# A change to a kernel

A Trainium2 kernel in raw Bass. Each change is traced through the code before it is run; then its result is given, and at the end why.

## The inputs

From the reference program:

~~~python
kernel_name = 'mk_decoder_postln_d4_seqx_r8_b44de6'
~~~

The reference program's inputs, by name, type and shape:

~~~text
x: float32 [4, 512, 128]
ctx_1024: float32 [4, 77, 128]
mask_1x1xSxS2_ik0: int32 [1, 1, 512, 77]
L0_attn_Wq: float32 [128, 128]
L0_attn_bq: float32 [128]
L0_attn_Wk: float32 [128, 128]
L0_attn_bk: float32 [128]
L0_attn_Wv: float32 [128, 128]
L0_attn_bv: float32 [128]
L0_attn_Wo: float32 [128, 128]
L0_attn_bo: float32 [128]
L0_xattn_Wk1: float32 [16, 128, 8]
L0_xattn_Wv1: float32 [16, 128, 8]
L0_xattn_Wq1: float32 [16, 128, 8]
L0_xattn_Wo1: float32 [128, 128]
L0_xattn_bo1: float32 [128]
L0_xattn_Wk2: float32 [16, 128, 8]
L0_xattn_Wv2: float32 [16, 128, 8]
L0_xattn_Wq2: float32 [16, 128, 8]
L0_xattn_Wo2: float32 [128, 128]
L0_xattn_bo2: float32 [128]
L0_xattn_Wf: float32 [128, 128]
L0_xattn_bf: float32 [128]
L0_xattn_g1: float32 [128]
L0_xattn_b1: float32 [128]
L0_xattn_g2: float32 [128]
L0_xattn_b2: float32 [128]
L0_xattn_g3: float32 [128]
L0_xattn_b3: float32 [128]
L0_ffn_w_int8: int32 [128, 128]
L0_ffn_weight_scale: float32 []
L0_ffn_bias: float32 [128]
L1_attn_Wq: float32 [128, 128]
L1_attn_bq: float32 [128]
L1_attn_Wk: float32 [128, 128]
L1_attn_bk: float32 [128]
L1_attn_Wv: float32 [128, 128]
L1_attn_bv: float32 [128]
L1_attn_Wo: float32 [128, 128]
L1_attn_bo: float32 [128]
L1_xattn_Wq: float32 [128, 128]
L1_xattn_bq: float32 [128]
L1_xattn_Wk: float32 [128, 128]
L1_xattn_bk: float32 [128]
L1_xattn_Wv: float32 [128, 128]
L1_xattn_bv: float32 [128]
L1_xattn_Wo: float32 [128, 128]
L1_xattn_bo: float32 [128]
L1_ffn_Wr: float32 [128, 8]
L1_ffn_br: float32 [8]
L1_ffn_W1: float32 [8, 128, 512]
L1_ffn_b1: float32 [8, 512]
L1_ffn_W2: float32 [8, 512, 128]
L1_ffn_b2: float32 [8, 128]
L2_attn_encoder_hidden_states: float32 [1, 256, 128]
L2_attn_scorer_logits: float32 [1, 256]
L2_attn_ln1_g: float32 [128]
L2_attn_ln1_b: float32 [128]
L2_attn_c_attn_w: float32 [128, 384]
L2_attn_c_attn_b: float32 [384]
L2_attn_attn_proj_w: float32 [128, 128]
L2_attn_attn_proj_b: float32 [128]
L2_attn_lnx_g: float32 [128]
L2_attn_lnx_b: float32 [128]
L2_attn_q_attn_w: float32 [128, 128]
L2_attn_q_attn_b: float32 [128]
L2_attn_x_kv_w: float32 [128, 256]
L2_attn_x_kv_b: float32 [256]
L2_attn_x_proj_w: float32 [128, 128]
L2_attn_x_proj_b: float32 [128]
L2_attn_ln2_g: float32 [128]
L2_attn_ln2_b: float32 [128]
L2_attn_fc_w: float32 [128, 512]
L2_attn_fc_b: float32 [512]
L2_attn_mlp_proj_w: float32 [512, 128]
L2_attn_mlp_proj_b: float32 [128]
L2_xattn_Wq: float32 [128, 128]
L2_xattn_bq: float32 [128]
L2_xattn_Wk: float32 [128, 128]
L2_xattn_bk: float32 [128]
L2_xattn_Wv: float32 [128, 128]
L2_xattn_bv: float32 [128]
L2_xattn_Wo: float32 [128, 128]
L2_xattn_bo: float32 [128]
L2_ffn_Wr: float32 [128, 16]
L2_ffn_br: float32 [16]
L2_ffn_W1: float32 [16, 128, 512]
L2_ffn_b1: float32 [16, 512]
L2_ffn_W2: float32 [16, 512, 128]
L2_ffn_b2: float32 [16, 128]
L3_attn_in_proj_weight: float32 [3072, 128]
L3_attn_in_proj_bias: float32 [3072]
L3_attn_out_proj_weight: float32 [128, 1024]
L3_attn_out_proj_bias: float32 [128]
L3_xattn_Wq: float32 [128, 128]
L3_xattn_bq: float32 [128]
L3_xattn_Wk: float32 [128, 128]
L3_xattn_bk: float32 [128]
L3_xattn_Wv: float32 [128, 128]
L3_xattn_bv: float32 [128]
L3_xattn_Wo: float32 [128, 128]
L3_xattn_bo: float32 [128]
L3_ffn_ws1: float32 [128, 128]
L3_ffn_bs1: float32 [128]
L3_ffn_ws2: float32 [128, 128]
L3_ffn_bs2: float32 [128]
L3_ffn_We1: float32 [31, 128, 128]
L3_ffn_Be1: float32 [31, 128]
L3_ffn_We2: float32 [31, 128, 128]
L3_ffn_Be2: float32 [31, 128]
L3_ffn_Wr: float32 [128, 31]
L3_ffn_br: float32 [31]
~~~

## The kernel

This version passes the check below. Parts that the changes do not touch are left out, as marked.

~~~python
from contextlib import ExitStack
import numpy as np
import concourse.bass as bass
from concourse import mybir
F32 = mybir.dt.float32
BF16 = mybir.dt.bfloat16
I32 = mybir.dt.int32
ALU = mybir.AluOpType
ACT = mybir.ActivationFunctionType
AX_X = mybir.AxisListType.X
P = 128
B, S, D = 4, 512, 128
QT = S // P
U = 2
H, DH = 16, D // 16
SC = 77
SE = 256
NB = 6
R_BIAS = NB * DH
R_MAX = R_BIAS + 3
R_END = R_MAX + 2
HG = 4
MASKED = -(2.0 ** 100)
# ... lines 24 to 26 left out
LH, LD = 16, 64
LP = LH * LD
G3 = P // B
U3 = 4
BAND = [(kt, qt) for qt in range(QT) for kt in range(max(qt - 1, 0), min(qt + 2, QT))]
PACKED = (
# ... lines 33 to 44 left out
ROWS = (
# ... lines 46 to 50 left out
def offsets(names):
    at, out = 0, {}
    for name, width in names:
        out[name] = (at, width)
        at += width
    return out, at
PACK_AT, PACK_W = offsets(PACKED)
ROW_AT, ROW_W = offsets(ROWS)
def since(eng, sem, n):
    if n > 0:
        eng.wait_ge(sem, n)
class Own:
    def __init__(self, eng, sem):
        self.eng, self.sem, self.n = eng, sem, 0
    def mark(self, ins):
        ins.then_inc(self.sem, 1)
        self.n += 1
    def wait(self):
        since(self.eng, self.sem, self.n)
class Stage:
    def __init__(self, nc, *names):
        self.nc, self.names = nc, names
    def __enter__(self):
        self.ctx = ExitStack()
        self.sems = [self.ctx.enter_context(self.nc.semaphore(n)) for n in self.names]
        self.block_ctx = ExitStack()
        self.block = self.block_ctx.enter_context(self.nc.Block())
        return self.block, *self.sems
    def __exit__(self, *e):
        self.block_ctx.__exit__(*e)
        if e[0] is None:
            numbers = sorted(s.num for s in self.sems)
            starts = [n for n in numbers if n - 1 not in numbers]
            ends = [n for n in numbers if n + 1 not in numbers]
            for first, last in zip(starts, ends):
                self.nc.gpsimd.sem_clear(range(first, last + 1))
            self.nc.all_engine_barrier()
        self.ctx.__exit__(*e)
        return False
class Attention:
    def __init__(self, name, q, kv, nk, scale, post, masks=None, rope=False, bias=None, local=False,
# ... lines 92 to 95 left out
        self.kn = min(nk, P)
        self.kt = (nk + P - 1) // P
        causal = masks == "causal"
        self.keys_of = [(t + 1) * P if causal else nk for t in range(QT)]
        self.first_q = [k * P if causal else 0 for k in range(self.kt)]
        self.mb = 1 if self.kt == 1 else 2
        self.max_steps, self.exp_steps = [], []
        for t in range(QT):
            per = min(512 // self.keys_of[t], HG)
            banks = [[(t, j) for j in range(j0, j0 + per)] for j0 in range(0, HG, per)]
            self.max_steps += [banks[b:b + self.mb] for b in range(0, len(banks), self.mb)]
        for k in range(self.kt):
            per = 512 // (S - self.first_q[k])
            self.exp_steps += [(k, range(j0, j0 + per)) for j0 in range(0, HG, per)]
def build(nc, io):
    ctx = ExitStack()
    with ctx:
        def sb(name, shape, dt=F32):
            return ctx.enter_context(nc.sbuf_tensor(name, shape, dt))
        def ps(name, shape):
            return ctx.enter_context(nc.psum_tensor(name, shape, F32))
        pack = sb("pack", [P, PACK_W])
        rows = sb("rows", [1, ROW_W])
        def col(name, a=0, b=None):
            at, width = PACK_AT[name]
            return pack[:, at + a:at + (width if b is None else b)]
        def row(name):
            at, width = ROW_AT[name]
            return rows[0:1, at:at + width]
# ... lines 125 to 146 left out
        k_parts = sb("k_parts", [P, 3, S], BF16)
        values = sb("values", [P, U, QT, H, 32])
        o_raw = sb("o_raw", [P, S])
        probs = sb("probs", [P, 2, HG, S])
        maxima = sb("maxima", [P, 4, QT, HG])
        max_parts = sb("max_parts", [P, 2, QT, 2, HG], BF16)
# ... lines 153 to 173 left out
        psE = ps("psE", [P, 2, 512])
        psA = ps("psA", [P, 512])
        psB = ps("psB", [P, 512])
        psO = psM[:, 2:4, :]
        loads = ctx.enter_context(nc.semaphore("loads"))
        loads3 = ctx.enter_context(nc.semaphore("loads3"))
        with Stage(nc, "cast", "zeroed", "halves_cast", "rolled", "own") as (block, cast, zeroed, halves_cast, rolled, own):
            mask_q_i = probs[:, 0, 0, 0:QT * SC].bitcast(I32)
            mask_k_i = probs[0:SC, 0, 1, :].bitcast(I32)
            w_q8_i = probs[:, 0, 2, 0:D].bitcast(I32)
            @block.sync
            def _(sp):
# ... lines 186 to 204 left out
            def _(pool):
                nc.gpsimd.memset(zeros_bf[:], 0.0).then_inc(cast, 1)
                nc.gpsimd.memset(k_stack[:], 1.0).then_inc(cast, 1)
                nc.gpsimd.memset(q_stack[:], 1.0).then_inc(cast, 1)
                nc.gpsimd.memset(values[:], 1.0)
                nc.gpsimd.memset(gates[:], 1.0)
                nc.gpsimd.memset(ones[:], 1.0)
# ... lines 212 to 234 left out
        def inverse_root(me, y, v):
            n = v.shape[1]
            me.mark(nc.vector.tensor_scalar(y.bitcast(I32), v.bitcast(I32), -0.5, 1597463007.0, ALU.mult, ALU.add))
            me.wait()
            for _ in range(4):
                t = newton[:, 0:n]
                me.mark(nc.vector.scalar_tensor_tensor(out=t, in0=y, scalar=-0.5, in1=y, op0=ALU.mult, op1=ALU.mult))
                me.wait()
                me.mark(nc.vector.tensor_tensor(t, t, v, ALU.mult))
                me.wait()
                me.mark(nc.vector.scalar_tensor_tensor(out=y, in0=t, scalar=1.5, in1=y, op0=ALU.add, op1=ALU.mult))
                me.wait()
# ... lines 247 to 262 left out
        def turn(pe, out, src, n=QT):
            for t in range(n):
                last = nc.tensor.transpose(out[:, t * P:(t + 1) * P], src[:, t, :], ident)
            return last
        def tokens_out(pe, out, lhsT, rhs, bias):
            for t in range(QT):
                last = nc.tensor.matmul(out[:, t * P:t * P + rhs.shape[-1]], lhsT[:, t * P:(t + 1) * P], rhs,
                                        start=True, stop=bias is None)
                if bias is not None:
                    last = nc.tensor.matmul(out[:, t * P:t * P + rhs.shape[-1]], ones[0:1, :], bias,
                                            start=False, stop=True)
            return last
        def max_mask(c, t):
            if c.masks == "causal":
                return masks_bf, 0, t * P, P
            if c.masks == "tril2" and t < 2:
                return masks_bf, 2 * P, t * P, (2 - t) * P
            if c.masks == "given":
                return ctx_mask_q, t * SC, 0, SC
            return None
        def exp_mask(c, k):
            if c.masks == "causal":
                return masks_bf, P, 0, P
            if c.masks == "tril2":
                return masks_bf, (5 - k) * P, 0, (k + 1) * P
            if c.masks == "given":
                return ctx_mask_k, 0, 0, S
            return None
        def plan(c):
            at = []
            def put(time, *item):
                at.append((time, len(at), item))
            groups = U * HG
            slot = {True: 3.6, False: 10.6 if c.masks is None else 7.5}[c.kt == 1]
            n_max = [(step, b) for step, banks in enumerate(c.max_steps) for b in range(len(banks))]
            for s in range(groups + 2):
                if s < groups:
                    for i, (step, b) in enumerate(n_max):
                        put(slot * (s + (i + 0.5) / len(n_max)), "max", s, step, b)
                    put(slot * (s + 1.02), "split", s)
                    put(slot * (s + 1.25), "rows", s)
                    put(slot * (s + 3.6), "gather", s)
                if s >= 2:
                    for i in range(len(c.exp_steps)):
                        put(slot * (s + (i + 0.6) / len(c.exp_steps)), "exp", s - 2, i)
            for n in range(U):
                t0 = -1000.0 if n == 0 else max(0.1, slot * HG * n - 36.0)
                gap = 1.9
                for i, what in enumerate(("q", "k", "v", "rq", "rk") if c.rope else ("q", "k", "v")):
                    put(t0 + gap * i, what, n)
                put(t0 + gap, "bias_rows", n)
                if n == 0:
                    put(t0 + 20.0, "k_first")
                pace = min(0.9, (slot * HG * n - t0 - 3 * gap - 0.5) / (4 * NB))
                for i in range(2 * NB):
                    put(t0 + 3 * gap + pace * i, "q_move", n, i)
                    if n:
                        put(t0 + 3 * gap + pace * (i + 2 * NB), "k_move", n, i)
                done = slot * (HG * n + 6.6)
                put(done + 0.3, "local", n)
                put(done + 1.5, "turn", n)
                put(done + 3.5, "out", n)
                put(done + 14.5, "back", n)
            at.sort()
            order, waiting, last_exp = [], [], []
            for _, _, item in at:
                order.append(item)
                if item[0] != "exp":
                    continue
                g, i = item[1:]
                waiting = [(left - 1, g1, k1) for left, g1, k1 in waiting]
                k = c.exp_steps[i][0]
                if i + 1 == len(c.exp_steps) or c.exp_steps[i + 1][0] != k:
                    waiting.append((2, g, k))
                over = (g, i) == (groups - 1, len(c.exp_steps) - 1)
                while waiting and (over or waiting[0][0] == 0):
                    _, g1, k1 = waiting.pop(0)
                    order.append(("values", g1, k1))
                    if k1 == c.kt - 1:
                        order.append(("o_copy", g1))
            return order
        def attention(c):
            nk, kn, KT, name = c.nk, c.kn, c.kt, c.name
            NM, NE = len(c.max_steps), len(c.exp_steps)
            order = plan(c)
            banks_x = [psB] + ([psM[:, 2, :], psM[:, 3, :]] if c.mb == 1 else [])
            NX = len(banks_x)
            x_use = {}
            for item in order:
                if item[0] in ("q", "k", "v", "rq", "rk", "rows", "gather", "turn", "out", "back") or (
                        item[0] == "local" and c.local):
                    x_use[item[0:2]] = len(x_use)
            QD, KD = 2 * NB, 2 * NB
            k_extra = (2 * 3 if c.bias is not None else 2 if c.zero_bias_rows else 0)
            kd_of = 16 * (KD + k_extra)
            exps_of = [sum(1 for k1, _ in c.exp_steps if k1 <= k) for k in range(KT)]
            with Stage(nc, "max_scored", "max_taken", "exp_scored", "exp_taken", "pv_done", "x_full0", "x_full1",
                       "x_full2", "x_free0", "x_free1", "x_free2", "q_split", "k_split", "k_roped", "q_moved0",
                       "q_moved1", "k_moved0", "k_moved1", "max_split", "rows_moved0", "rows_moved1", "o_copied",
                       "out_ready", "own_dve", "own_pool") as (
                           block, max_scored, max_taken, exp_scored, exp_taken, pv_done, x_full0, x_full1,
                           x_full2, x_free0, x_free1, x_free2, q_split, k_split, k_roped, q_moved0,
                           q_moved1, k_moved0, k_moved1, max_split, rows_moved0, rows_moved1, o_copied,
                           out_ready, own_dve, own_pool):
                q_moved, k_moved = [q_moved0, q_moved1], [k_moved0, k_moved1]
                rows_moved = [rows_moved0, rows_moved1]
                x_full, x_free = [x_full0, x_full1, x_full2], [x_free0, x_free1, x_free2]
                def wait_full(eng, what, i):
                    n = x_use[what, i]
                    eng.wait_ge(x_full[n % NX], n // NX + 1)
                    return banks_x[n % NX], x_free[n % NX]
                def wait_freed(eng, what, i):
                    n = x_use[what, i]
                    eng.wait_ge(x_free[n % NX], n // NX + 1)
                def pair_of(g, j):
                    return HG * (g % 2) + j
                @block.tensor
                def _(pe):
                    def bank_x(what, i):
                        n = x_use[what, i]
                        since(pe, x_free[n % NX], n // NX)
                        return banks_x[n % NX], x_full[n % NX]
                    def add_mask(view, lo, mask, opens):
                        both, at, _, wide = mask
                        for half in range(2):
                            side = 0 if 64 * half == lo else 1
                            last = nc.tensor.matmul(view, ident_bf[lo:lo + 64, side, 0:view.shape[0]],
                                                    both[lo:lo + 64, side, at:at + wide].unsqueeze(1)
                                                    .to_broadcast([64, view.shape[1], wide]),
                                                    start=opens and half == 0, stop=not opens and half == 1)
                        return last
                    def masked_heads(out, n_heads, width, lo, mask, score):
                        view = out[:, 0:n_heads * width].rearrange("p (h k) -> p h k", h=n_heads)
                        whole = mask is not None and mask[3] == width
                        if whole:
                            add_mask(view, lo, mask, True)
                        for i in range(n_heads):
                            last = score(i, out[:, i * width:(i + 1) * width], not whole, mask is None or (whole and i == n_heads - 1))
                            if mask is not None and not whole:
                                last = add_mask(view[:, i:i + 1, mask[2]:mask[2] + mask[3]], lo, mask, False)
                        return last
                    for item in order:
                        task = item[0]
                        if task == "max":
                            s, step, b = item[1:]
                            u, g = divmod(s, HG)
                            lo = 64 * (g // 2)
                            if g == 0 and step == 0 and b == 0:
                                pe.wait_ge(q_moved[u], 16 * QD)
                                pe.wait_ge(k_moved[u], kd_of)
                            n = NM * s + step
                            if b == 0:
                                since(pe, max_taken, n - 1)
                            out = psM[:, c.mb * (n % 2) + b, :]
                            heads = c.max_steps[step][b]
                            t = heads[0][0]
                            keys, mask = c.keys_of[t], max_mask(c, t)
                            last = masked_heads(
                                out, len(heads), keys, lo, mask, lambda i, to, start, stop: nc.tensor.matmul(
                                    to, q_stack[lo:lo + R_MAX, u, pair_of(g, heads[i][1]), t * P:(t + 1) * P],
                                    k_stack[lo:lo + R_MAX, u, pair_of(g, heads[i][1]), 0:keys], start=start, stop=stop))
                            if b == len(c.max_steps[step]) - 1:
                                last.then_inc(max_scored, 1)
                        elif task == "exp":
                            s, i = item[1:]
                            u, g = divmod(s, HG)
                            lo = 64 * (g // 2)
                            if i == 0:
                                pe.wait_ge(rows_moved[s % 2], 32 * (s // 2 + 1))
                            n = NE * s + i
                            since(pe, exp_taken, n - 1)
                            k, heads = c.exp_steps[i]
                            q0 = c.first_q[k]
                            width, mask = S - q0, exp_mask(c, k)
                            out = psE[0:kn, n % 2, :]
                            last = masked_heads(
                                out, len(heads), width, lo, mask, lambda i, to, start, stop: nc.tensor.matmul(
                                    to, k_stack[lo:lo + R_END, u, pair_of(g, heads[i]), k * P:k * P + kn],
                                    q_stack[lo:lo + R_END, u, pair_of(g, heads[i]), q0:S], start=start, stop=stop))
                            last.then_inc(exp_scored, 1)
                        elif task == "values":
                            s, k = item[1:]
                            u, g = divmod(s, HG)
                            pe.wait_ge(exp_taken, NE * s + exps_of[k])
                            if k == 0:
                                since(pe, o_copied, s)
                                if g == 0:
                                    wait_freed(pe, "v", u)
                            q0 = c.first_q[k]
                            for j in range(HG):
                                h = 2 * pair_of(g, j) + g // 2
                                last = nc.tensor.matmul(psA[32 * j:32 * j + 32, q0:S], values[0:kn, u, k, h, :],
                                                        probs[0:kn, (KT * s + k) % 2, j, q0:S], start=k == 0,
                                                        stop=k == KT - 1, tile_position=(0, 32 * j))
                            last.then_inc(pv_done, 1)
                        elif task == "q":
                            i = item[1]
                            out, full = bank_x("q", i)
                            nc.tensor.matmul(out[:, :], col(f"{name}_wq"), c.q(i), start=True, stop=True).then_inc(full, 1)
                        elif task == "k":
                            i = item[1]
                            out, full = bank_x("k", i)
                            nc.tensor.matmul(out[:, 0:nk], col(f"{name}_wk"), c.kv(i), start=True, stop=True)\
                                .then_inc(full, 1)
                        elif task == "v":
                            i = item[1]
                            out, full = bank_x("v", i)
                            for k in range(KT):
                                has = f"{name}_bv" in ROW_AT
                                last = nc.tensor.matmul(out[0:kn, k * D:(k + 1) * D], c.kv(i)[:, k * P:k * P + kn],
                                                        col(f"{name}_wv"), start=True, stop=not has)
                                if has:
                                    last = nc.tensor.matmul(out[0:kn, k * D:(k + 1) * D], ones[0:1, 0:kn],
                                                            row(f"{name}_bv"), start=False, stop=True)
                            last.then_inc(full, 1)
                        elif task == "rq":
                            i = item[1]
                            wait_freed(pe, "q", i)
                            out, full = bank_x("rq", i)
                            nc.tensor.matmul(out[:, :], col("rot"), q_full, start=True, stop=True).then_inc(full, 1)
                        elif task == "rk":
                            i = item[1]
                            wait_freed(pe, "k", i)
                            out, full = bank_x("rk", i)
                            nc.tensor.matmul(out[:, :], col("rot"), k_full, start=True, stop=True).then_inc(full, 1)
                        elif task == "rows":
                            s = item[1]
                            pe.wait_ge(max_split, s + 1)
                            out, full = bank_x("rows", s)
                            out = out[0:2 * HG, :].bitcast(BF16)
                            for t in range(QT):
                                last = nc.tensor.transpose(out[:, t * P:(t + 1) * P],
                                                           max_parts[:, s % 2, t].rearrange("p a j -> p (a j)"),
                                                           ident_bf[:, 0, :])
                            last.then_inc(full, 1)
                        elif task == "gather":
                            s = item[1]
                            pe.wait_ge(o_copied, s + 1)
                            out, full = bank_x("gather", s)
                            turn(pe, out, o_raw[:].rearrange("p (t n) -> p t n", n=P)).then_inc(full, 1)
                        elif task == "local" and c.local:
                            i = item[1]
                            out, full = bank_x("local", i)
                            for t in range(QT):
                                kts = [k for k, q in BAND if q == t]
                                for k in kts:
                                    at = BAND.index((k, t)) * P
                                    last = nc.tensor.matmul(out[:, t * P:(t + 1) * P], col("band", at, at + P),
                                                            values[:, i, k, :, 0:DH], start=(k == kts[0]),
                                                            stop=(k == kts[-1]))
                            last.then_inc(full, 1)
                        elif task == "turn":
                            i = item[1]
                            if c.local:
                                wait_freed(pe, "local", i)
                            else:
                                wait_freed(pe, "gather", HG * i + HG - 1)
                            out, full = bank_x("turn", i)
# ... lines 521 to 531 left out
                def move_k(eng, n, i):
                    j, hb = divmod(i, 2)
                    lo = 64 * hb + DH * j
                    part = (0, 1, 2, 0, 1, 0)[j]
                    if i == 0:
                        eng.wait_ge(k_split, n + 1)
                    eng.dma_start(k_stack[lo:lo + DH, n, :, 0:nk], k_parts[64 * hb:64 * hb + 64, part, 0:nk])\
                        .then_inc(k_moved[n], 16)
                @block.scalar
                def _(act):
                    for item in order:
                        task = item[0]
                        if task == "k":
                            i = item[1]
                            src, free = wait_full(act, "k", i)
                            since(act, k_split, i)
                            bk = col(f"{name}_bk") if f"{name}_bk" in PACK_AT else 0.0
                            nc.scalar.activation(k_full[:, 0:nk], src[:, 0:nk], ACT.Identity, bias=bk).then_inc(free, 1)
                        elif task == "v":
                            i = item[1]
                            src, free = wait_full(act, "v", i)
                            nc.scalar.copy(values[0:kn, i, 0:KT, :, 0:DH],
                                           src[0:kn, 0:KT * D].rearrange("p (k h d) -> p k h d", k=KT, h=H))\
                                .then_inc(free, 1)
                        elif task == "k_first":
                            for i in range(KD):
                                move_k(act, 0, i)
                        elif task == "exp":
                            s, i = item[1:]
                            k, heads = c.exp_steps[i]
                            n, m = NE * s + i, KT * s + k
                            since(act, pv_done, m - 1)
                            act.wait_ge(exp_scored, n + 1)
                            q0 = c.first_q[k]
                            nc.scalar.activation(probs[0:kn, m % 2, heads[0]:heads[-1] + 1, q0:S],
                                                 psE[0:kn, n % 2, 0:len(heads) * (S - q0)].rearrange(
                                                     "p (h q) -> p h q", h=len(heads)), ACT.Exp).then_inc(exp_taken, 1)
                        elif task == "rows":
# ... lines 570 to 573 left out
                        elif task == "o_copy":
                            s = item[1]
                            act.wait_ge(pv_done, KT * (s + 1))
                            if s:
                                wait_full(act, "gather", s - 1)
                            nc.scalar.copy(o_raw[:], psA[:]).then_inc(o_copied, 1)
                        elif task == "turn":
                            i = item[1]
# ... lines 582 to 585 left out
                        elif task == "back":
                            i = item[1]
                            src, free = wait_full(act, "back", i)
                            if c.post.affine:
                                g, b = (col(v) for v in c.post.affine)
                                nc.scalar.activation(c.post.dest[:, i, :], src[:, :], ACT.Identity, bias=b, scale=g)\
                                    .then_inc(free, 1)
                            else:
                                nc.scalar.copy(c.post.dest[:, i, :], src[:, :]).then_inc(free, 1)
                def split_q(dve, me):
                    me.mark(nc.vector.tensor_copy(q_parts[:, 0, :], q_full))
                    me.wait()
                    me.mark(nc.vector.tensor_tensor(q_tmp, q_full, q_parts[:, 0, :], ALU.subtract))
                    me.wait()
                    me.mark(nc.vector.tensor_copy(q_parts[:, 1, :], q_tmp))
                    me.wait()
                    nc.vector.tensor_tensor(q_parts[:, 2, :], q_tmp, q_parts[:, 1, :], ALU.subtract).then_inc(q_split, 1)
                @block.vector
                def _(dve):
                    me = Own(dve, own_dve)
                    for item in order:
                        task = item[0]
                        if task == "q":
                            i = item[1]
                            src, free = wait_full(dve, "q", i)
                            bq = col(f"{name}_bq") if f"{name}_bq" in PACK_AT else 0.0
                            nc.vector.tensor_scalar(q_full, src[:, :], bq, c.scale, ALU.add, ALU.mult).then_inc(free, 1)
                            if c.rope:
# ... lines 614 to 662 left out
                        elif task == "gather":
                            s = item[1]
                            u, g = divmod(s, HG)
                            src, free = wait_full(dve, "gather", s)
                            if u and g == 0:
                                wait_freed(dve, "turn", u - 1)
                            sums = src[:, :].rearrange("p (t h e) -> p t h e", t=QT, h=HG)
# ... lines 670 to 676 left out
                            nc.vector.tensor_tensor(dest, sums[:, :, :, 0:DH],
                                                    share.unsqueeze(3).to_broadcast([P, QT, HG, DH]), ALU.mult)\
                                .then_inc(free, 1)
                        elif task == "local" and c.local:
                            i = item[1]
                            src, free = wait_full(dve, "local", i)
# ... lines 683 to 747 left out
        def flat(ap):
            return ap.rearrange("p t d -> p (t d)")
        class Post:
            def __init__(self, run, turned, dest, affine=None):
                self.run, self.turned, self.dest, self.affine = run, turned, dest, affine
        def add_norm(dve, me, u, y, free):
            me.mark(nc.vector.tensor_tensor(flat(yt[:, u]), flat(y), flat(xt[:, u]), ALU.add))
            me.wait()
            dve.sem_inc(free, 1)
            layer_norm(me, xt[:, u], yt[:, u], 1e-5)
        def relu_add_norm(dve, me, u, y, free):
            me.mark(nc.vector.scalar_tensor_tensor(out=flat(yt[:, u]), in0=flat(y), scalar=0.0, in1=flat(xt[:, u]),
                                                   op0=ALU.max, op1=ALU.add))
            me.wait()
            dve.sem_inc(free, 1)
            layer_norm(me, yt[:, u], yt[:, u], 1e-6)
        def gain_shift(me, out, g, b):
            for t in range(QT):
                me.mark(nc.vector.tensor_tensor(out[:, t, :], out[:, t, :], col(g), ALU.mult))
            me.wait()
            for t in range(QT):
                me.mark(nc.vector.tensor_tensor(out[:, t, :], out[:, t, :], col(b), ALU.add))
            me.wait()
        def twice_norm(dve, me, u, y, free):
            me.mark(nc.vector.tensor_scalar(flat(yt[:, u]), flat(y), 0.0, 2.0, ALU.max, ALU.mult))
            me.wait()
            dve.sem_inc(free, 1)
            layer_norm(me, yt[:, u], yt[:, u], 1e-6)
            gain_shift(me, yt[:, u], "g2", "b2")
        def inner_first(dve, me, u, y, free):
            me.mark(nc.vector.tensor_tensor(flat(hres[:, u]), flat(y), flat(xt[:, u]), ALU.add))
            me.wait()
            dve.sem_inc(free, 1)
            layer_norm(me, yt[:, u], hres[:, u], 1e-5)
        def inner_second(dve, me, u, y, free):
            me.mark(nc.vector.tensor_tensor(flat(hres[:, u]), flat(y), flat(hres[:, u]), ALU.add))
            me.wait()
            dve.sem_inc(free, 1)
            layer_norm(me, yt[:, u], hres[:, u], 1e-5)
        def turn_stage(src, dest, before=None, affine=None):
            with Stage(nc, "ready", "full", "free", "own") as (block, ready, full, free, own):
                @block.vector
                def _(dve):
                    me = Own(dve, own)
                    for u in range(U):
                        if before is not None:
                            before(me, u)
                        dve.sem_inc(ready, 1)
                @block.tensor
                def _(pe):
                    for u in range(U):
                        pe.wait_ge(ready, u + 1)
                        since(pe, free, u)
                        turn(pe, psA, src[:, u]).then_inc(full, 1)
                @block.scalar
                def _(act):
                    for u in range(U):
                        act.wait_ge(full, u + 1)
                        if affine:
                            g, b = (col(v) for v in affine)
                            nc.scalar.activation(dest[:, u, :], psA[:], ACT.Identity, bias=b, scale=g).then_inc(free, 1)
                        else:
                            nc.scalar.copy(dest[:, u, :], psA[:]).then_inc(free, 1)
        def linear_stage(inT, w, bias, after, before=None):
            with Stage(nc, "ready", "a_full", "a_free", "b_full", "b_free", "done", "own") as (
# ... lines 813 to 815 left out
                def _(dve):
                    me = Own(dve, own)
                    if before is not None:
                        for u in range(U):
                            before(me, u)
                            dve.sem_inc(ready, 1)
                    for u in range(U):
                        dve.wait_ge(b_full, u + 1)
                        after(dve, me, u, psB[:].rearrange("p (t d) -> p t d", d=D), b_free)
                        dve.sem_inc(done, 1)
                @block.tensor
                def _(pe):
                    if before is not None:
                        for u in range(U):
                            pe.wait_ge(ready, u + 1)
                            since(pe, a_free, u)
                            turn(pe, psA, yt[:, u]).then_inc(a_full, 1)
                    for u in range(U):
                        if before is not None:
# ... lines 835 to 837 left out
                    for u in range(U):
                        pe.wait_ge(done, u + 1)
                        since(pe, a_free, (turns - 1) * U + u)
                        turn(pe, psA, xt[:, u]).then_inc(a_full, 1)
                @block.scalar
                def _(act):
                    for n in range(turns * U):
                        act.wait_ge(a_full, n + 1)
                        dest = xT if n >= (turns - 1) * U else inT
                        nc.scalar.copy(dest[:, n % U, :], psA[:]).then_inc(a_free, 1)
        def l0x_tail(dve, me, u, y, free):
            me.mark(nc.vector.scalar_tensor_tensor(out=flat(yt[:, u]), in0=flat(y), scalar=0.0, in1=flat(yt[:, u]),
                                                   op0=ALU.max, op1=ALU.add))
            me.wait()
            dve.sem_inc(free, 1)
            layer_norm(me, yt[:, u], yt[:, u], 1e-6)
            gain_shift(me, yt[:, u], "g3", "b3")
            me.mark(nc.vector.tensor_tensor(flat(yt[:, u]), flat(yt[:, u]), flat(xt[:, u]), ALU.add))
            me.wait()
            layer_norm(me, xt[:, u], yt[:, u], 1e-5)
# ... lines 858 to 897 left out
        def mlp_stage():
            with Stage(nc, "h_full", "h_done", "y_full", "y_free", "x_done", "a_full", "own") as (
                    block, h_full, h_done, y_full, y_free, x_done, a_full, own):
                @block.tensor
                def _(pe):
# ... lines 903 to 917 left out
                    for u in range(U):
                        pe.wait_ge(x_done, 2 * u + 1)
                        turn(pe, psA, xt[:, u]).then_inc(a_full, 1)
                        pe.wait_ge(x_done, 2 * u + 2)
                @block.scalar
                def _(act):
                    for n in range(U * FT1):
                        u, f = divmod(n, FT1)
                        act.wait_ge(h_full, n + 1)
                        nc.scalar.activation(probs[:, u % 2, f, :], psE[:, n % 2, :], ACT.Gelu_apprx_tanh,
                                             bias=col("fc_b", f, f + 1)).then_inc(h_done, 1)
                    for u in range(U):
                        act.wait_ge(a_full, u + 1)
                        nc.scalar.copy(xT[:, u, :], psA[:]).then_inc(x_done, 1)
                @block.vector
                def _(dve):
# ... lines 934 to 949 left out
            def per_token(ap):
                return ap.unsqueeze(2).to_broadcast(wide)
# ... lines 952 to 986 left out
        def moe_stage(li, n_exp, n_routed, top, ft, func, weights, per_slot, store=None,
                      residuals=1):
            b1 = f"e{li}_b1"
            J = U * n_exp
            RING = 4
            only_act = func != ACT.Relu
            def hidden_bank(n):
                if only_act:
                    return psM[:, n % 2, :]
                return (psM if n % 2 == 0 else psE)[:, n // 2 % 2, :]
            with Stage(nc, "w_loaded0", "w_loaded1", "w_loaded2", "w_loaded3", "r_full", "r_max", "r_exp", "g_ready", "b_full", "b_free", "a_full", "a_free",
# ... lines 998 to 1001 left out
                def hidden_taken(eng, n):
                    if only_act:
                        since(eng, act_h, n)
                    else:
                        since(eng, act_h, (n + 1) // 2)
                        since(eng, dve_h, n // 2)
                @block.sync
                def _(sp):
                    for n in range(J // per_slot):
                        since(sp, down, per_slot * (n - RING + 1))
                        sp.dma_start(experts[:, n % RING, :], io[weights][n % (n_exp // per_slot)])\
                            .then_inc(w_loaded[n % RING], 16)
                    if store is not None:
                        for u in range(U):
                            sp.wait_ge(x_done, u + 1)
                            sp.dma_start(store(u), xt[:, u:u + 1]).then_inc(stored, 16)
                        sp.wait_ge(stored, 16 * U)
                def w_of(j, up, f):
                    at = (j % per_slot) * 2 * ft * P + (0 if up else ft * P) + f * P
                    return experts[:, j // per_slot % RING, at:at + P]
                @block.tensor
                def _(pe):
# ... lines 1024 to 1037 left out
                    def down_proj(j):
                        hidden_taken(pe, ft * (j + 1))
                        since(pe, taken, j - 1)
                        for t in range(QT):
                            for f in range(ft):
                                last = nc.tensor.matmul(psO[:, j % 2, t * P:(t + 1) * P],
                                                        probs[:, j % 2, f, t * P:(t + 1) * P], w_of(j, False, f),
                                                        start=f == 0, stop=f == ft - 1)
                        last.then_inc(down, 1)
# ... lines 1047 to 1068 left out
                    if store is None:
                        for u in range(U):
                            pe.wait_ge(x_done, u + 1)
                            since(pe, a_free, U + u)
                            turn(pe, psA, xt[:, u]).then_inc(a_full, 1)
                def hidden(eng, j, f):
                    u, n = j // n_exp, ft * j + f
                    e = j % n_exp
                    eng.wait_ge(h_full, n + 1)
                    if f < 2:
                        since(eng, down, j - 1)
                    return probs[:, j % 2, f, :], hidden_bank(n), col(b1, e * ft + f, e * ft + f + 1)
                @block.scalar
                def _(act):
                    for u in range(U):
# ... lines 1084 to 1086 left out
                        for e in range(n_exp):
# ... lines 1088 to 1092 left out
                            if e == 0:
                                act.wait_ge(a_full, u + 1)
                                nc.scalar.copy(gatesT[0:n_exp, u, :], psA[0:n_exp, :]).then_inc(a_free, 1)
                    if store is None:
                        for u in range(U):
                            act.wait_ge(a_full, U + u + 1)
                            nc.scalar.copy(xT[:, u, :], psA[:]).then_inc(a_free, 1)
                def gated(dve, me, j):
                    u, e = divmod(j, n_exp)
                    dve.wait_ge(down, j + 1)
                    me.wait()
                    for t in range(QT):
                        last = nc.vector.scalar_tensor_tensor(out=hres[:, u, t, :], in0=psO[:, j % 2, t * P:(t + 1) * P],
                                                              scalar=gates[:, u, t, e:e + 1], in1=hres[:, u, t, :],
                                                              op0=ALU.mult, op1=ALU.add)
                        me.mark(last)
                    me.wait()
                    dve.sem_inc(taken, 1)
# ... lines 1111 to 1113 left out
                    def hidden_of(j):
                        for f in range(ft):
                            if not only_act and (ft * j + f) % 2 == 1:
                                out, src, bias = hidden(dve, j, f)
                                nc.vector.tensor_scalar(out, src, bias, 0.0, ALU.add, ALU.max).then_inc(dve_h, 1)
# ... lines 1119 to 1142 left out
        def group_attention(first):
            HB = 4
            NG = LH // HB
# ... lines 1146 to 1158 left out
            with Stage(nc, "x_in", "x_out", "b_full", "b_free", "a_full", "a_free", "s_full", "s_free", "p_ready",
# ... lines 1160 to 1163 left out
                def _(sp):
                    for w in range(U3):
                        sp.dma_start(xg[:, w, :].rearrange("p (b n) -> p b n", b=B),
                                     x_all[:, :, bass.ds(first + w * G3, G3)]).then_inc(x_in, 16)
                    for w in range(U3):
                        sp.wait_ge(a_free, 4 * (w + 1))
                        sp.dma_start(x_all[:, :, bass.ds(first + w * G3, G3)],
                                     xg[:, w, :].rearrange("p (b n) -> p b n", b=B)).then_inc(x_out, 16)
                    sp.wait_ge(x_out, 16 * U3)
                @block.tensor
                def _(pe):
                    for w in range(U3):
                        pe.wait_ge(x_in, 16 * U3)
                        x_w = xg[:, w, :]
                        since(pe, a_free, 4 * w)
                        nc.tensor.transpose(psA[:, 0:P], x_w, ident).then_inc(a_full, 1)
                        for n in range(4):
                            since(pe, b_free, 7 * w + n)
# ... lines 1182 to 1192 left out
                        def scores(g):
                            m = NG * w + g
                            pe.wait_ge(b_free, 7 * w + 4)
                            since(pe, s_free, m - 1)
                            out = psM[:, m % 2, :]
                            nc.tensor.matmul(out, ident_bf[:, 0, :], same_bf[:], start=True, stop=False)
                            for j, h in enumerate(heads_of[g]):
                                lo = LD * (h % 2)
                                last = nc.tensor.matmul(out[:, j * P:(j + 1) * P], qT3[lo:lo + LD, h // 2, :],
                                                        kT3[lo:lo + LD, h // 2, :], start=False, stop=j == HB - 1)
                            last.then_inc(s_full, 1)
                        def turned(g):
                            m = NG * w + g
                            pe.wait_ge(p_ready, m + 1)
                            since(pe, t_free, m - 1)
                            for j in range(HB):
                                last = nc.tensor.transpose(psE[:, m % 2, j * P:(j + 1) * P],
                                                           p3[:, m % 2, j * P:(j + 1) * P], ident)
                            last.then_inc(t_full, 1)
                        def pv(g):
                            m = NG * w + g
                            pe.wait_ge(t_free, m + 1)
                            pe.wait_ge(b_free, 7 * w + 6)
                            since(pe, pv_free, m - 1)
                            for j, h in enumerate(heads_of[g]):
                                last = nc.tensor.matmul(psO[:, m % 2, j * (LD + 1):(j + 1) * (LD + 1)],
                                                        pT3[:, m % 2, j * P:(j + 1) * P], v3[:, h, :],
                                                        start=True, stop=True)
                            last.then_inc(pv_full, 1)
# ... lines 1222 to 1239 left out
                        pe.wait_ge(x_done, w + 1)
                        nc.tensor.transpose(psA[:, 0:P], new_t[:, w, :], ident).then_inc(a_full, 1)
                @block.scalar
                def _(act):
                    for w in range(U3):
                        act.wait_ge(a_full, 4 * w + 1)
                        nc.scalar.copy(xg_t[:, w, :], psA[:, 0:P]).then_inc(a_free, 1)
                        def exp(g):
                            m = NG * w + g
                            act.wait_ge(shifted, m + 1)
                            nc.scalar.activation(p3[:, m % 2, :], p3[:, m % 2, :], ACT.Exp, scale=LD ** -0.5)\
                                .then_inc(p_ready, 1)
                        def keys_first(g):
                            m = NG * w + g
                            act.wait_ge(t_full, m + 1)
                            since(act, pv_full, m - 1)
                            nc.scalar.copy(pT3[:, m % 2, :], psE[:, m % 2, :]).then_inc(t_free, 1)
# ... lines 1257 to 1261 left out
                        for n in range(2):
                            act.wait_ge(a_full, 4 * w + 2 + n)
                            if n == 0:
                                since(act, b_full, 7 * w)
                            nc.scalar.copy(oT3[:, n * 512:(n + 1) * 512], psA[:]).then_inc(a_free, 1)
                        act.wait_ge(a_full, 4 * w + 4)
                        nc.scalar.copy(xg[:, w, :], psA[:, 0:P]).then_inc(a_free, 1)
                @block.vector
                def _(dve):
# ... lines 1271 to 1328 left out
        def load_units(pair):
            with Stage(nc, "in_x") as (block, in_x):
                @block.sync
                def _(sp):
                    for u in range(U):
                        b = bass.ds(pair * U + u, 1)
                        sp.dma_start(xt[:, u:u + 1], io["x"].rearrange("b (t p) d -> p b t d", p=P)[:, b])\
                            .then_inc(in_x, 16)
                        sp.dma_start(ctxT[:, u:u + 1, :], io["ctxT"][:, b, :]).then_inc(in_x, 16)
                    sp.wait_ge(in_x, 32 * U)
# ... lines 1339 to 1365 left out
                def _(sp):
                    for u in range(U):
                        sp.dma_start(x_all[:, bass.ds(pair * U + u, 1), :], xT[:, u:u + 1, :]).then_inc(kept, 16)
                    sp.wait_ge(kept, 16 * U)
        with Stage(nc, "dummy") as (block, dummy):
            @block.sync
            def _(sp):
                sp.dma_start(in_w, io["in_w"]).then_inc(loads3, 16)
                sp.dma_start(out_w, io["out_w"]).then_inc(loads3, 16)
                for n in range(2):
                    sp.dma_start(l3_bv[n], io["l3_bv"][:, n * 512:(n + 1) * 512]).then_inc(loads3, 16)
                sp.wait_ge(loads3, 16 * 4)
# ... lines 1378 to 1381 left out
            def _(pool):
                nc.gpsimd.memset(values[:], 1.0)
        with nc.Fori(0, B // U) as pair:
            with Stage(nc, "in_x", "full", "free") as (block, in_x, full, free):
                @block.sync
                def _(sp):
                    for u in range(U):
                        b = bass.ds(pair * U + u, 1)
                        sp.dma_start(xT[:, u:u + 1, :], x_all[:, b, :]).then_inc(in_x, 16)
                        sp.dma_start(ctxT[:, u:u + 1, :], io["ctxT"][:, b, :]).then_inc(in_x, 16)
                    sp.wait_ge(in_x, 32 * U)
                @block.tensor
                def _(pe):
                    pe.wait_ge(in_x, 32 * U)
                    for u in range(U):
                        since(pe, free, u)
                        turn(pe, psA, xT[:, u].rearrange("p (t n) -> p t n", n=P)).then_inc(full, 1)
                @block.scalar
                def _(act):
                    for u in range(U):
                        act.wait_ge(full, u + 1)
                        nc.scalar.copy(flat(xt[:, u]), psA[:]).then_inc(free, 1)
            attention(Attention("L3c", x_unit, ctx_unit, SC, DH ** -0.5, std))
            moe_stage(3, E3, E3 - 1, K3, 1, ACT.Gelu, "experts3", 4, residuals=2,
                      store=lambda u: io["out"].rearrange("b (t p) d -> p b t d", p=P)[:, bass.ds(pair * U + u, 1)])
def kernel(**a):
# ... lines 1408 to 1432 left out
    t["same_q"] = np.tile(same, (1, 4))
# ... lines 1434 to 1438 left out
    t["iota"] = np.tile(np.arange(32), (P, 1))
    def heads(w):
        return w.transpose(1, 0, 2).reshape(D, D)
# ... lines 1442 to 1484 left out
    def experts(w1, w2):
        n, _, hidden = w1.shape
        w2 = w2.reshape(n, hidden // P, P, D).transpose(0, 2, 1, 3).reshape(n, P, hidden)
        return np.concatenate([w1, w2], 2)
# ... lines 1489 to 1512 left out
    io = {k: nc.dram_tensor(f"{k}_dram", v.shape, mybir.dt.from_np(v.dtype), kind="ExternalInput").ap()
          for k, v in arrays.items()}
    io["out"] = nc.dram_tensor("out_dram", (B, S, D), F32, kind="ExternalOutput").ap()
# ... lines 1516 to 1519 left out
~~~

## The check

Each version is built for the chip and then run in the instruction-level simulator with its race detector on. The run must end, and the outputs must be finite and agree with the reference within bounds. A version can fail by a data race, a semaphore race, a deadlock, NaN or inf, wrong values, a read of memory that it has not written, or a refusal by the build. The simulator fills memory that was never written with NaN and refuses most reads of bytes that still belong to an earlier tile. The race detector takes semaphore waits and drains, with what follows from them, as order. Queue order serves between TensorE's matmuls and transposes, except in the row-tile case below; on another engine it does not order a compute instruction's write after an earlier compute instruction's read, whatever the distance. It also counts as data races, when nothing orders them, two engines on one PSUM bank and 32-partition quadrant, reads included; two matmuls from different row tiles of one tiling mode into one bank and quadrant; and two Pool instructions in which different Q7 cores both read or both write the same 16 partitions, the cores being counted from each operand's start partition. A wait on an engine's compute instruction covers its earlier compute instructions. Most reads of SBUF or PSUM bytes last written under another tensor's name are refused, padding included.

## Change 1, to the kernel above

~~~diff
--- before.py
+++ after.py
@@ -330,15 +330,15 @@
                 if item[0] != "exp":
                     continue
                 g, i = item[1:]
-                waiting = [(left - 1, g1, k1) for left, g1, k1 in waiting]
+                waiting = sorted((left - 1, g1, k1, half) for left, g1, k1, half in waiting)
                 k = c.exp_steps[i][0]
                 if i + 1 == len(c.exp_steps) or c.exp_steps[i + 1][0] != k:
-                    waiting.append((2, g, k))
+                    waiting += [(2, g, k, 0), (3 if c.kt > 1 else 2, g, k, 1)]
                 over = (g, i) == (groups - 1, len(c.exp_steps) - 1)
                 while waiting and (over or waiting[0][0] == 0):
-                    _, g1, k1 = waiting.pop(0)
-                    order.append(("values", g1, k1))
-                    if k1 == c.kt - 1:
+                    _, g1, k1, half = waiting.pop(0)
+                    order.append(("values", g1, k1, half))
+                    if k1 == c.kt - 1 and half:
                         order.append(("o_copy", g1))
             return order
         def attention(c):
@@ -441,20 +441,23 @@
                                     q_stack[lo:lo + R_END, u, pair_of(g, heads[i]), q0:S], start=start, stop=stop))
                             last.then_inc(exp_scored, 1)
                         elif task == "values":
-                            s, k = item[1:]
+                            s, k, half = item[1:]
                             u, g = divmod(s, HG)
                             pe.wait_ge(exp_taken, NE * s + exps_of[k])
-                            if k == 0:
+                            if k == 0 and half == 0:
                                 since(pe, o_copied, s)
                                 if g == 0:
                                     wait_freed(pe, "v", u)
-                            q0 = c.first_q[k]
+                            middle = (c.first_q[k] + S) // 2
+                            q0, q1 = (middle, S) if half else (c.first_q[k], middle)
                             for j in range(HG):
                                 h = 2 * pair_of(g, j) + g // 2
-                                last = nc.tensor.matmul(psA[32 * j:32 * j + 32, q0:S], values[0:kn, u, k, h, :],
-                                                        probs[0:kn, (KT * s + k) % 2, j, q0:S], start=k == 0,
-                                                        stop=k == KT - 1, tile_position=(0, 32 * j))
-                            last.then_inc(pv_done, 1)
+                                last = nc.tensor.matmul(psA[32 * j:32 * j + 32, q0:q1], values[0:kn, u, k, h, :],
+                                                        probs[0:kn, (KT * s + k) % 2, j, q0:q1],
+                                                        start=k == 0 and half == 0,
+                                                        stop=k == KT - 1 and half == 1, tile_position=(0, 32 * j))
+                            if half:
+                                last.then_inc(pv_done, 1)
                         elif task == "q":
                             i = item[1]
                             out, full = bank_x("q", i)
~~~

### Trace

**Step 1. Hunks.**
- `plan`: `waiting` entries gain `half`, are sorted by (left, g, k, half), and each k adds two entries. The countdowns are 2 and 3 for `kt > 1`, and 2 and 2 for `kt == 1`. `o_copy` follows half 1 of the last k.
- PE "values": unpacks `half`; the `o_copied` and v waits move to k 0, half 0; columns become `q0:q1`; `start` and `stop` are conditioned on half; `pv_done` rises on half 1 only. It touches psA, `probs`, `values` and `pv_done`.

**Step 2. Item shapes.** Does another consumer unpack a three-part "values" item? `x_use` takes `item[0:2]` of listed tasks, and "values" is not listed. The printed ACT branches and the visible DVE branches have no "values" case. "o_copy" keeps its form. The remaining DVE, pool and sync branches are partly left out; nothing printed there takes this item.

**Step 3. Column ranges.**
- `first_q` 0: halves [0,256) and [256,512).
- Causal k=1: middle (128+512)//2 = 320, so [128,320) and [320,512).
- Causal k=2: [256,384) and [384,512).
- Causal k=3: [384,448) and [448,512).

Each union equals the old `q0:S`. Output and `probs` slices have equal widths, at fp32 offsets inside one 2 KiB bank. Nothing is lost or doubled.

**Step 4. Written bits.** k=0, half 0 starts at columns 0..255 for j=0..3, one quadrant each. Is half 1 with `start=False` adding to old contents? The Trainium skill's PSUM page states that a first matmul flag clears the bits of the whole 2 KiB bank over the quadrants written, and that a later unflagged matmul overwrites where the bit is clear. Columns 256..511 have clear bits when k=0, half 1 arrives, so it overwrites. A second `start` there would have cleared half 0's bits; the code avoids that. Output partitions 32j..32j+31 fill their quadrant, so neighbouring quadrants' bits do not mix. Later k values add.

Half 0 of `kt == 1` never gets `stop`; the same page says that flag has no effect, and columns keep their sums. Values are correct provided k=0, half 0 comes first and k=0, half 1 precedes any other write to [256,512).

**Step 5. Order, noncausal kt=4.** There are 4 exp steps per k, 16 per group. k=0 is added at index 3: half 0 follows index 5, half 1 follows index 6. k=1 is added at 7: after 9 and 10. k=3 is added at 15: after 17 and 18, then `o_copy`. The next group's k=0 half 0 follows index 21. The order is right, and `since(pe, o_copied, s)` at half 0 protects psA for both halves.

**Step 6. Order, causal.** Steps are k0: 0–3, k1: 4–7, k2: 8–9, k3: 10, so NE = 11.
- After 5: k0h0. After 6: k0h1. After 9: k1h0. After 10: k1h1.
- At 11 the list is (0,k2,0),(1,k2,1),(1,k3,0),(2,k3,1): k2h0.
- At 12: (0,k2,1),(0,k3,0): both, k2h1 first.
- At 13: k3h1, then `o_copy`.

k0h1 precedes k1h0, so the overlap [256,320) is safe. At the final flush, index 10 of group 7, the list is (0,k1,1),(1,k2,0),(2,k2,1),(2,k3,0),(3,k3,1), already ordered. Appended entries hold 2 or 3, so the head is always a minimum. `pv_done` rises in k order.

**Step 7. Slot reuse in `probs`.** ACT waits `since(act, pv_done, m - 1)`, which now means half 1 of chunk m-2 is complete. Half 0 is earlier on PE, and matmuls complete in program order according to the tensor page. Both reads of the slot are therefore covered. Every PE read of `probs` still follows `exp_taken >= NE*s + exps_of[k]` in each half.

**Step 8. Can the delay deadlock?** PE exp n needs ACT exps through n-2.
- Noncausal: k0h1 follows 6 and is needed by ACT exp 8. Similarly 10 versus 12, 14 versus 16, 18 versus 20.
- Causal k0: after 6, needed by 8.
- Causal k1: directly after PE exp 10, needed by ACT exp 10. PE exp 10 needs only exps through 8, so PE reaches it.
- Causal k2: after PE exp 12, needed by ACT exp 11 (m=4, `pv_done >= 3`). PE exp 12 needs exps through 10; only exp 13 needs exp 11. k2h1 comes before exp 13. k2h0 needs 10 exps. This passes with no spare step.
- Causal k3: after 13, needed by index 15.

**Step 9. Other PE work inside the tight causal window.** Does anything between exps 11 and 12 wait for ACT work queued behind exp 11? Slot is 7.5, and the window is 7.5·(s'+0.0545) to 7.5·(s'+0.1455), s' = 3..9. "rows" sits at fraction 0.25, "gather" at 0.6, "split" at 0.02. The unit-1 projections with t0 = 0.1 end at 3.9, before s'=3 (22.9).

"turn" 0 is at 51.0, "out" 0 at 53.0, "back" 0 at 64.0. Window s'=7 is 52.91–53.59, so "out" falls inside. Its bank predecessor is "turn", queued at 51.0 before ACT exp 11, and the next x user is "rows" at 54.375. Its own PE lines are left out, yet the schedule puts no ACT item that it could need behind exp 11. "max" items at fraction 0.136 wait for `max_taken`; its increment is left out, and in the printed order no ACT x item lies inside the window. No cycle appears.

**Step 10. `o_copy` against "gather".** Causal `o_copy` s lands at s+3.236, noncausal kt=4 at about s+3.16, a kt=2 form at s+3.325 and kt=1 at s+3.4. "gather" s is at s+3.6, so PE's `o_copied >= s+1` is met in order. ACT's `wait_full(gather, s-1)` refers to s+2.6, earlier. The PE read of `o_raw` stays guarded.

**Step 11. kt=1.** Both halves are added with 2 at index 3 and popped after 5, half 0 then half 1. Each runs `kn` = 77 rows. `wait_freed(pe, "v", u)` at half 0 covers half 1 on the same queue. `pv_done` is one per group; `o_copy` needs `KT*(s+1)` = s+1.

**Step 12. Weighing.** No count, bank or range disagrees. The riskiest new access is the unflagged k=0, half 1 write into [256,512), closed by `start=k == 0 and half == 0` clearing the bank's bits first. The tightest wait is causal k2h1 after exp 12, closed by `since(pe, exp_taken, n - 1)`. The forecast is that the version passes.

Verdict before the run: it passes the check (chance of passing: 88 in 100).

### Result

The version passed the check.

## Why change 1 passed

A near version deadlocked:

~~~text
DeadlockException: Deadlock detected!
simulate(): machine quiescent with 12 timeline(s) still parked — deadlock:
  Core 0: PE waits for ACT, ACT waits for PE.
  The program has branches, so an instruction said to be still to come may never run.
  Core 0: PE is stuck at I-4291 (EventSemaphore, just before kernel.py:265): o_copied (Sem183) is 0 and must be >= 1. ACT I-4691 (TensorCopy, kernel.py:582) would add 1, but comes 1 instruction after I-4689, where ACT is stuck; 7 more instructions would add to it.
[cut]
~~~

From that version to this one:

~~~diff
--- before.py
+++ after.py
@@ -334,5 +334,5 @@
                 k = c.exp_steps[i][0]
                 if i + 1 == len(c.exp_steps) or c.exp_steps[i + 1][0] != k:
-                    waiting += [(2, g, k, 0), (3, g, k, 1)]
+                    waiting += [(2, g, k, 0), (3 if c.kt > 1 else 2, g, k, 1)]
                 over = (g, i) == (groups - 1, len(c.exp_steps) - 1)
                 while waiting and (over or waiting[0][0] == 0):
~~~

In `plan`, `o_copy` follows the last half of "values", and PE's "gather" waits on it with `pe.wait_ge(o_copied, s + 1)`. That half must therefore stand before "gather" s in `order`. For `kt == 1` there are four exp steps per group and "gather" s sits at slot·(s+3.6).

With `3 if c.kt > 1 else 2`, half 1 is queued after exp index 1 of the next group, at s+3.4, so `o_copy` comes first.

The near version used 3 everywhere. Half 1 then followed exp index 2 at s+3.65, after "gather". PE stopped on `o_copied` at 0, needing 1, just before the transpose in `turn`, which fits "gather" 0. ACT I-4691, the `o_copy`, lay just behind I-4689. ACT likely waited there for `exp_scored` or `pv_done`, both of which PE had yet to raise. The message does not say which.

With larger `kt`, a count of 3 still lands early: s+3.1625 with 16 exp steps and about s+3.236 in the causal case.

The split itself holds because only k 0, half 0 carries `start`. By the PSUM page this clears the bank's written bits, so half 1 overwrites its columns first. The deciding rule, in-order queues with a wait ahead of its own producer, comes from the code and the message.

On a chip. No chip run of this version is shown, and a pass in the simulator leaves that open.

The trace in hindsight. The forecast was right. Step 10 decided it: for `kt == 1` it set `o_copy` at s+3.4 against "gather" at s+3.6, and step 11 confirmed both halves after index 5. 

Step 12 ranked causal k2h1 as the tightest wait and did not mention that one more countdown step in `kt == 1` gives s+3.65, past "gather"; the near version's run shows that cliff. Step 9 rested on left-out PE lines for "out", and step 2 on left-out branches. The pass settles both doubts for the simulator.

To carry over. When a change delays work in a statically sorted schedule, recompute its place for each configuration, the one with fewest steps per group included, against every wait on the same queue that depends on it.
